# A change to a kernel

A Trainium2 kernel in raw Bass. Each change is traced through the code before it is run; then its result is given, and at the end why.

## The inputs

The reference program's inputs, by name, type and shape:

~~~text
x: float32 [2, 256, 96, 96]
L0_conv_w_a: float32 [9, 256, 3, 3]
L0_conv_w_b: float32 [9, 256, 3, 3]
L0_conv_w_c: float32 [9, 256, 3, 3]
L0_conv_w_d: float32 [9, 256, 3, 3]
L0_conv_w_proj: float32 [256, 1280, 1, 1]
L0_conv_b_proj: float32 [256]
L0_conv_gn_gamma: float32 [256]
L0_conv_gn_beta: float32 [256]
L0_ffn_router_w: float32 [8, 256]
L0_ffn_w1: float32 [8, 256, 256]
L0_ffn_b1: float32 [8, 256]
L0_ffn_w2: float32 [8, 256, 256]
L0_ffn_b2: float32 [8, 256]
~~~

## The kernel

This version passes the check below. Parts that the changes do not touch are left out, as marked.

~~~python
from contextlib import ExitStack
import numpy as np
import concourse.bass as bass
from concourse import mybir
ALU = mybir.AluOpType
ACT = mybir.ActivationFunctionType
AX = mybir.AxisListType
F32 = mybir.dt.float32
F32R = mybir.dt.float32r
F16 = mybir.dt.float16
I32 = mybir.dt.int32
ds = bass.ds
IMAGES, C, H, W = 2, 256, 96, 96
CC = C // 128
PIX = H * W
TOKENS = IMAGES * PIX
DILS = (1, 4, 8, 12)
NB = len(DILS)
PAD = max(DILS)
ROWS = H + 2 * PAD
TAPS = 9
GCOL = 3 * NB * 3 * TAPS
HCOL = NB * 3 * TAPS
FCOL = NB * TAPS
R = 4
T = R * W
GROUPS = H // R
R2 = 12
BATCHES = H // R2
SCALE = 1024.0
LN1_EPS, LN2_EPS, GN_EPS = 1e-6, 1e-5, 1e-5
GN_GROUPS = 32
E = 8
TC = 384
TT = TC // 128
TP = 2 * TT
CPAIRS = PIX // (2 * TC)
PAIRS = IMAGES * CPAIRS
TILES = TOKENS // 128
TOP = 2
S = 256
CAP = TOKENS + S
ETILES = TOKENS * TOP // S + E
XC = C + 4
MARK = C
XROWS = E * CAP + E * S
BIG = 1e30
def shape_constants():
    x = np.arange(W)
    shift = np.zeros((W, 1 + 2 * NB, W), np.float32)
# ... lines 51 to 74 left out
    return {
# ... lines 76 to 82 left out
        "k_order": np.tile(np.arange(E, 0, -1, dtype=np.float32), (128, 1)),
        "k_before": np.stack([np.triu(np.ones((128, 128)), 1), np.ones((128, 128))], 1).astype(np.float16),
        "k_region": np.tile(np.arange(E, dtype=np.float32) * CAP, (128, 1)),
        "k_etiles": np.tile(np.arange(ETILES, dtype=np.float32), (128, 1)),
# ... lines 87 to 89 left out
def build(nc, a):
    with ExitStack() as ctx:
        def sbuf(on, name, shape, dt=F32):
            return on.enter_context(nc.sbuf_tensor(name, shape, dt))
        def psum(on, name, shape, dt=F32):
            return on.enter_context(nc.psum_tensor(name, shape, dt))
        def sem(name):
            return ctx.enter_context(nc.semaphore(name))
        def sems(names):
            return [sem(n) for n in names.split()]
        y_dram = nc.dram_tensor("y_scratch", [IMAGES, 128, CC, PIX], F32).ap()
        res_dram = nc.dram_tensor("res_scratch", [2 * PAIRS, 128, TT * C], F32).ap()
        xs_dram = nc.dram_tensor("expert_in", [XROWS, XC], F32).ap()
        ys_dram = nc.dram_tensor("expert_out", [TOP * TOKENS + 2 * E * S, C], F32).ap()
        wg_dram = nc.dram_tensor("wg_scratch", [2, 128, CC * GCOL], F32).ap()
        wp_dram = nc.dram_tensor("wp_scratch", [2, 128, 5 * CC * C], F32).ap()
# ... lines 106 to 126 left out
        with ExitStack() as r1:
# ... lines 128 to 135 left out
            filt_t = sbuf(r1, "filt_t", [2 * FCOL, PIX], F16)
            with ExitStack() as r2:
                shift = sbuf(r2, "shift", [W, 1 + 2 * NB, W])
                rot = sbuf(r2, "rot", [W, 3, FCOL])
                fa = sbuf(r2, "fa", [W, R2 * FCOL])
                fb = sbuf(r2, "fb", [W, R2 * FCOL])
                fr = sbuf(r2, "fr", [W, 3, R2 * FCOL])
                f16 = sbuf(r2, "f16", [W, R2, 2, FCOL], F16)
                fred = sbuf(r2, "fred", [W, 3, R2 * NB])
        with ExitStack() as r1:
            sel = sbuf(r1, "sel", [2 * FCOL, NB * 3 * 2, W], F16)
            band = sbuf(r1, "band", [W, NB, W], F16)
            wp = sbuf(r1, "wp", [128, 2, 5 * CC, C], F32R)
            bands = sbuf(r1, "bands", [W, 2, 2, 3, T], F16)
            cat_hi = sbuf(r1, "cat_hi", [128, 2, CC, T], F32R)
# ... lines 151 to 215 left out
            o_out = sbuf(r1, "o_out", [128, 2, CC, TC])
        with ExitStack() as r1:
            ps_tok = psum(r1, "ps_tok", [128, 2, R, C])
            ps_ch = psum(r1, "ps_ch", [128, CC, 512])
            ps_g = psum(r1, "ps_g", [128, 2, 512])
        with ExitStack() as r1:
            ps_f = psum(r1, "ps_f", [128, 512])
            ps_ft = psum(r1, "ps_ft", [128, 2, 1024], F16)
        with ExitStack() as r1:
            ps_b = psum(r1, "ps_b", [128, 4, 512])
            ps_o = psum(r1, "ps_o", [128, CC, 512])
            ps_y = psum(r1, "ps_y", [128, CC, 512])
        with ExitStack() as r1:
# ... lines 229 to 242 left out
            "tok_ready mv_done std_done rstd_done nmr_done")
        xn_done, rows_hi_done, rows_lo_done, ch_ready, xc_hi_done, xc_lo_done = sems(
            "xn_done rows_hi_done rows_lo_done ch_ready xc_hi_done xc_lo_done")
        g_ready, g_copied, taps_centre, taps_near, taps_added = sems(
            "g_ready g_copied taps_centre taps_near taps_added")
        wg_loaded, wp_loaded, shift_loaded = sems("wg_loaded wp_loaded shift_loaded")
        f_ready, f_dve, f_sub, f_exp, f_hi_done, f_split, ft_ready, ft_copied = sems(
            "f_ready f_dve f_sub f_exp f_hi_done f_split ft_ready ft_copied")
        bc_ready, masked, out_ready, cat_hi_done, cat_done = sems("bc_ready masked out_ready cat_hi_done cat_done")
        proj_done, y_done, y_seen = sems("proj_done y_done y_seen")
        y_stored = sems("y_stored0 y_stored1")
        gn_dve, gn_act, gn_pe, gn_late = sems("gn_dve gn_act gn_pe gn_late")
        c_loaded = sems("c_loaded00 c_loaded01 c_loaded10 c_loaded11")
        c_relu, c_x1, c_tok, c_mv, c_std, c_rstd, c_nmr, c_lnd = sems(
# ... lines 257 to 263 left out
        e_turned, e_hi_done, e_lo_done, e_used, w_ready, e_first, e_act_done = sems(
            "e_turned e_hi_done e_lo_done e_used w_ready e_first e_act_done")
        h_hi_done, h_lo_done, e_second, e_out_done, e_sent = sems("h_hi_done h_lo_done e_second e_out_done e_sent")
# ... lines 267 to 270 left out
        N_ENG = 5
        sync = nc.sync
        def leave(eng):
            if eng is sync:
                eng.sem_inc(phase_left, 1)
            else:
                eng.drain().then_inc(phase_left, 1)
        def enter(eng, phases):
            eng.wait_ge(phase_left, phases)
            eng.sem_inc(phase_entered, 1)
        def at_value(eng, x):
            return x if isinstance(x, int) else eng.snap(x)
        def three_passes(eng, out, lhs, rhs, start, stop):
            for n, (p, q) in enumerate(((0, 0), (0, 1), (1, 0))):
                mm = eng.matmul(out, lhs[p], rhs[q], start=start and n == 0, stop=stop and n == 2)
            return mm
        N_CONST = 7
        MASKS = GROUPS * NB * 6
        STEPS = GROUPS * (NB + 1)
        CATS = STEPS * CC
        TOP_ENDS = 1
        UNSCALE = 1.0 / (SCALE * SCALE)
        counted = [
            bc_ready, c_based, c_cht, c_either, c_gap, c_lnd, c_lntd, c_mv, c_nmr, c_pick, c_pos, c_ranked, c_relu, c_resd,
            c_routed, c_rstd, c_slotted, c_std, c_tok, c_x1, cat_done, cat_hi_done, ch_ready, e_act_done, e_first,
            e_hi_done, e_lo_done, e_out_done, e_second, e_sent, e_turned, e_used, f_dve, f_exp, f_hi_done, f_ready,
            f_split, f_sub, ft_copied, ft_ready, g_copied, g_ready, h_hi_done, h_lo_done, masked, mv_done, nmr_done,
            o_copied, o_first, o_summed, o_turned, out_ready, proj_done, rows_hi_done, rows_lo_done, rstd_done, std_done,
            taps_added, taps_centre, taps_near, tok_ready, w_ready, wg_loaded, wp_loaded, shift_loaded, xc_hi_done, xc_lo_done,
            xn_done, y_done, y_seen, *c_loaded, *c_stored, *e_loaded, *o_loaded, *o_stored, *x_loaded, *y_stored,
        ]
        def wait(eng, signal, count):
            eng.wait_ge(signal, count + 1)
        def wait_first(eng, signal, count):
            wait(eng, signal, count)
            eng.sem_inc(passed, 1)
        block = ctx.enter_context(nc.Block())
        @block.sync
        def _(sp):
# ... lines 310 to 323 left out
            with sp.Fori(0, IMAGES) as m:
# ... lines 325 to 335 left out
                enter(sp, m * (3 * N_ENG) + 2 * N_ENG)
                sp.dma_start(shift[:], a["k_shift"]).then_inc(shift_loaded, 16)
                sp.dma_start(rot[:], a["k_rot"]).then_inc(shift_loaded, 16)
                leave(sp)
# ... lines 340 to 354 left out
            enter(sp, 7 * N_ENG)
            def load(m, k, v):
                for u in range(2):
                    off, img = at_value(sp, k * (2 * TC) + u * TC), m
                    wait(sp, c_tok, k * 2 + (m * (2 * CPAIRS) + u + 1))
                    sp.dma_start(c_x[:, v, u], x_dram[img, :, :, ds(off, TC)]).then_inc(c_loaded[2 * v + u], 16)
                    sp.dma_start(c_y[:, v, u], y_dram[img, :, :, ds(off, TC)]).then_inc(c_loaded[2 * v + u], 16)
            def store(pair):
                for u in range(2):
                    grp = at_value(sp, pair * 2 + u)
                    wait(sp, c_resd, pair * 2 + (u + 1))
                    sp.dma_start(res_dram[grp], c_res[:, u].rearrange("p k c -> p (k c)")).then_inc(c_stored[u], 16)
            for dst, src in ((same[:], a["k_same"]), (router[:], a["router"]), (order[:], a["k_order"]),
                             (before[:], a["k_before"]), (region[:], a["k_region"]), (etiles[:], a["k_etiles"]),
                             (token[:], a["k_token"])):
                sp.dma_start(dst, src).then_inc(consts_in, 16)
            load(0, 0, 0)
            sp.dma_start(w_stage[:].rearrange("p e c -> p (e c)"), a["w1"]).then_inc(w_loaded, 16)
            for e in range(E):
                sp.dma_start(xs_dram[E * CAP + e * S:E * CAP + (e + 1) * S], a["k_fill"][E + e]).then_inc(zeroed, 16)
            load(0, 1, 1)
            sp.wait_ge(cw_lo, 1)
            sp.dma_start(w_stage[:].rearrange("p e c -> p (e c)"), a["w2"]).then_inc(w_loaded, 16)
            for m in range(IMAGES):
                with sp.Fori(1 - m, CPAIRS // 2) as t:
                    for v in range(2):
                        load(m, t * 2 + v, v)
# ... lines 382 to 396 left out
            with sp.Fori(0, ETILES // 2) as t:
                for u in range(2):
                    row = sp.value_load(etable[0:1, 1, ds(t * 2 + u, 1)], min_val=0, max_val=XROWS - S)
                    wait(sp, e_used, t * 2 + (u + 1))
                    sp.dma_start(e_x[:, u].rearrange("p j c -> p (j c)"),
                                 xs_dram[ds(row, S)].rearrange("(p j) c -> p (j c)", p=128)).then_inc(e_loaded[u], 16)
            leave(sp)
            enter(sp, 9 * N_ENG)
# ... lines 405 to 414 left out
        def _(pe):
# ... lines 416 to 421 left out
            with pe.Fori(0, IMAGES) as m:
# ... lines 423 to 425 left out
                def tokens(k, u):
                    wait(pe, x_loaded[u], m * (8 * GROUPS) + (k - u) * 8 + 16)
                    for r in range(R):
                        for c in range(CC):
                            mm = pe.transpose(ps_tok[0:W, u, r, c * 128:(c + 1) * 128],
                                              x_in[:, u, c, r * W:(r + 1) * W], ident[:])
                    mm.then_inc(tok_ready, 1)
                def channels(k, u):
                    wait(pe, xn_done, at(k) + 1)
                    wait(pe, xc_lo_done, at(k))
                    for r in range(R):
                        for c in range(CC):
                            mm = pe.transpose(ps_ch[:, c, r * W:(r + 1) * W],
                                              xn[:, u, r, c * 128:(c + 1) * 128], ident[0:W, 0:W])
                    mm.then_inc(ch_ready, 1)
                def tap_products(k, u, rows):
                    wait(pe, xc_lo_done, at(k) + 1)
                    for r in rows:
                        wait(pe, g_copied, at(k) * R + (r + 1))
                        for c in range(CC):
                            mm = three_passes(pe, ps_g[0:W, r % 2, 0:GCOL],
                                              [z[:, u, c, r * W:(r + 1) * W] for z in (xc_hi, xc_lo)],
                                              [wg[:, p, c] for p in range(2)], c == 0, c == CC - 1)
                        mm.then_inc(g_ready, 1)
                def step(k, u, first=False, last=False):
                    channels(k, u)
                    if not last:
                        tokens(k + 2, u)
                    if not first:
                        tap_products(k - 1, 1 - u, (2, 3))
                    tap_products(k, u, (0, 1))
# ... lines 457 to 463 left out
                step(GROUPS - 2, 0, last=True)
                step(GROUPS - 1, 1, last=True)
                tap_products(GROUPS - 1, 1, (2, 3))
                leave(pe)
                enter(pe, m * (3 * N_ENG) + 2 * N_ENG)
                wait_first(pe, shift_loaded, m * 32 + 32)
                with pe.Fori(0, BATCHES) as k:
                    n = m * BATCHES + k
                    row = pe.snap(k * R2 + PAD)
                    out = ps_f[0:W, 0:R2 * FCOL].rearrange("p (r b k) -> p r b k", r=R2, b=NB)
                    wait(pe, f_split, n)
                    for b in range(NB):
                        for s, j in enumerate((0, 2)):
                            pe.matmul(out[:, :, b, :], shift[:, 1 + 2 * b + s], taps[:, ds(row, R2), b, j, :],
                                      start=(b == 0 and s == 0), stop=False, skip_group_check=True)
                    mm = pe.matmul(out, shift[:, 0], taps[:, ds(row, R2), :, 1, :], start=False, stop=True,
                                   skip_group_check=True)
                    mm.then_inc(f_ready, 1)
                    wait(pe, f_split, n + 1)
                    wait(pe, ft_copied, n)
                    for r in range(R2):
                        mm = pe.transpose(ps_ft[0:2 * FCOL, r // 6, (r % 6) * W:(r % 6 + 1) * W],
                                          f16[:, r].rearrange("p a f -> p (a f)"), ident16[:, 0])
                    mm.then_inc(ft_ready, 1)
                leave(pe)
                enter(pe, m * (3 * N_ENG) + 3 * N_ENG)
                wait(pe, wp_loaded, m * 64 + 64)
                def broadcast(g, b, parts):
                    for n in parts:
                        k = (g * NB + b) * 6 + n
                        wait(pe, masked, m * MASKS + (k + 1))
                        pe.matmul(ps_b[0:W, k % 4, 0:T], sel[:, b * 6 + n], filt_t[:, g * T:(g + 1) * T],
                                  start=True, stop=True).then_inc(bc_ready, 1)
                def branch(g, b, chunks):
                    if b < NB:
                        wait(pe, masked, m * MASKS + ((g * NB + b) * 6 + 6 + 4))
                    for c in chunks:
                        k = (g * (NB + 1) + b) * 2 + c
                        wait(pe, cat_done, m * CATS + (k + 1))
                        for r in range(R):
# ... lines 504 to 510 left out
                            for n, (src, p, rhs) in enumerate(todo):
                                mm = pe.matmul(ps_o[:, c, r * W:(r + 1) * W], rows16[:, src, p, c * 128:(c + 1) * 128],
                                               rhs, start=n == 0, stop=n == len(todo) - 1)
                        mm.then_inc(out_ready, 1)
                def project(g, b):
                    s = g * (NB + 1) + b
# ... lines 517 to 520 left out
                    for o in range(CC):
                        for c in range(CC):
                            mm = three_passes(pe, ps_y[:, o, 0:T],
                                              [wp[:, p, blk * CC + c, o * 128:(o + 1) * 128] for p in range(2)],
                                              [z[:, s % 2, c] for z in (cat_hi, cat_lo)],
                                              b == 0 and c == 0, b == NB and c == CC - 1)
                    mm.then_inc(proj_done, 1)
                broadcast(0, 0, range(6))
                for g in range(GROUPS):
# ... lines 530 to 548 left out
            pe.wait_ge(gn_dve, 1)
            pe.matmul(ps_p[:, 0:4], same[:], gn_mv[:, :, 0], start=True, stop=True).then_inc(gn_pe, 1)
            pe.wait_ge(gn_dve, 4)
            pe.matmul(ps_r[:, 0:4], same[:], gn_tmp[:, 2], start=True, stop=True).then_inc(gn_pe, 1)
            def rank(pair):
                wait(pe, c_either, pair + 1)
                pe.matmul(ps_p[:, 0:(TP + 1) * E], before[:, 0], either[:].rearrange("p t e -> p (t e)"),
                          start=True, stop=False, skip_group_check=True)
                for k in range(TP):
                    pe.matmul(ps_p[:, (k + 1) * E:(TP + 1) * E].rearrange("p (t e) -> p t e", e=E), before[:, 1],
                              either[:, k:k + 1].broadcast_to([128, TP - k, E]),
                              start=False, stop=False, skip_group_check=True)
                pe.matmul(ps_p[:, 0:(TP + 1) * E].rearrange("p (t e) -> p t e", e=E), before[:, 1],
                          either[:, TP:TP + 1].broadcast_to([128, TP + 1, E]),
                          start=False, stop=True, skip_group_check=True).then_inc(c_ranked, 1)
            def turn(pair, v, first=False):
                for u in range(2):
                    wait(pe, c_x1, pair * 2 + (u + 1))
                    if not first:
                        wait(pe, c_resd, pair * 2 + (u - 1))
                    for k in range(TT):
                        for c in range(CC):
                            mm = pe.transpose(ps_ct[:, u, k, c * 128:(c + 1) * 128],
                                              c_x[:, v % 2, u, c, k * 128:(k + 1) * 128], ident[:])
                    mm.then_inc(c_tok, 1)
# ... lines 574 to 592 left out
            def step(pair, v):
                turn(pair, v)
                rank(pair - 3)
                route(pair - 1, (v + 3) % 4)
# ... lines 597 to 611 left out
            def turn_in(n, u):
                wait(pe, e_loaded[u], (n - u) * 8 + 16)
                for j in range(S // 128):
                    for c in range(CC):
                        mm = pe.transpose(ps_x[:, u, c, j * 128:(j + 1) * 128], e_x[:, u, j, c * 128:(c + 1) * 128],
                                          ident[:])
                mm.then_inc(e_turned, 1)
            def first_product(n, u):
                wait(pe, e_lo_done, n + 1)
                wait(pe, w_ready, n + 1)
                for f in range(CC):
                    for c in range(CC):
                        mm = three_passes(pe, ps_1[:, u, f], [w1_now[:, u, p, c, f * 128:(f + 1) * 128] for p in range(2)],
                                          [z[:, u, c] for z in (e_hi, e_lo)], c == 0, c == CC - 1)
                mm.then_inc(e_first, 1)
            def second_product(n, u):
                e = pe.value_load(etable[0:1, 0, ds(n, 1)], min_val=0, max_val=E - 1)
                wait(pe, h_lo_done, n + 1)
                for j in range(S // 128):
                    for f in range(CC):
                        mm = three_passes(pe, ps_2[:, u, j], [z[:, u, f, j * 128:(j + 1) * 128] for z in (h_hi, h_lo)],
                                          [w2[:, ds(e, 1), p, f * C:(f + 1) * C].rearrange("p o f -> p (o f)")
                                           for p in range(2)], f == 0, f == CC - 1)
                mm.then_inc(e_second, 1)
# ... lines 636 to 655 left out
            with pe.Fori(0, PAIRS) as t:
                for u in range(2):
                    wait(pe, o_summed, t * 2 + (u + 3))
                    wait(pe, o_copied, t * 2 + (u + 1))
                    for k in range(TT):
                        for c in range(CC):
                            mm = pe.transpose(ps_t[:, u, c, k * 128:(k + 1) * 128],
                                              o_sum[:, u, k, c * 128:(c + 1) * 128], ident[:])
                    mm.then_inc(o_turned, 1)
        @block.scalar
        def _(act):
            act.sem_inc(g_copied, 2)
            act.sem_inc(o_copied, 2)
            act.wait_ge(consts_in, 16 * N_CONST)
            act.activation(wg_split[:, 0], wg_stage[:], ACT.Copy).then_inc(w_hi_done, 1)
            act.activation(wp_split[:, 0], wp_stage[:], ACT.Copy).then_inc(w_hi_done, 1)
            leave(act)
            with act.Fori(0, IMAGES) as m:
                enter(act, m * (3 * N_ENG) + N_ENG)
                at = lambda k: m * GROUPS + k
                def deviation(k, u):
                    wait(act, mv_done, at(k) + 1)
                    act.activation(std[0:W, u], mv[0:W, u, :, 1], ACT.Sqrt, bias=eps[0:W, 0:1]).then_inc(std_done, 1)
                def normalise(k, u, rows, wait_rows=True):
                    wait(act, nmr_done, at(k) + 1)
                    if wait_rows:
                        wait(act, rows_lo_done, at(k) - 1)
                    for r in rows:
                        last = act.activation(xn[:, u, r], ps_tok[0:W, u, r], ACT.Identity,
                                              bias=nmr[0:W, u, r:r + 1], scale=rstd[0:W, u, r:r + 1])
                    if R - 1 in rows:
                        last.then_inc(xn_done, 1)
                def keep_products(k, u, rows):
                    wait(act, taps_added, at(k))
                    for r in rows:
                        wait(act, g_ready, at(k) * R + (r + 1))
                        act.activation(g_rows[:, u, r].rearrange("p i b k -> p (i b k)"),
                                       ps_g[0:W, r % 2, 0:GCOL], ACT.Copy).then_inc(g_copied, 1)
                def step(k, u, first=False, last=0):
                    wait(act, ch_ready, at(k) + 1)
                    act.activation(xc_hi[:, u], ps_ch[:, :, 0:T], ACT.Copy).then_inc(xc_hi_done, 1)
                    if last < 2:
                        normalise(k + 1, 1 - u, (0, 1), not first)
# ... lines 699 to 714 left out
                        step(t * 2 + u, u)
                step(GROUPS - 2, 0, last=1)
                step(GROUPS - 1, 1, last=2)
                keep_products(GROUPS - 1, 1, (2, 3))
                leave(act)
                enter(act, m * (3 * N_ENG) + 2 * N_ENG)
                with act.Fori(0, BATCHES) as k:
                    n = m * BATCHES + k
                    col = act.snap(k * (R2 * W))
                    col2 = act.snap(k * (R2 * W) + R2 * W // 2)
                    wait(act, f_sub, n + 1)
                    act.activation(fb[:], fa[:], ACT.Exp).then_inc(f_exp, 1)
                    wait(act, ft_ready, n + 1)
                    act.activation(filt_t[:, ds(col, R2 * W // 2)], ps_ft[0:2 * FCOL, 0, 0:R2 * W // 2], ACT.Copy)
                    act.activation(filt_t[:, ds(col2, R2 * W // 2)], ps_ft[0:2 * FCOL, 1, 0:R2 * W // 2],
                                   ACT.Copy).then_inc(ft_copied, 1)
                leave(act)
                enter(act, m * (3 * N_ENG) + 3 * N_ENG)
                with act.Fori(0, GROUPS // 2) as t:
                    for u in range(2):
                        for b in range(NB + 1):
                            s = u * (NB + 1) + b
# ... lines 737 to 753 left out
            def relu(pair, v):
                for u in range(2):
                    at = [at_value(act, pair * CC + c) for c in range(CC)]
                    wait_first(act, c_loaded[v % 2 * 2 + u], (pair - v % 2) * 16 + 32)
                    for c in range(CC):
                        last = act.activation(c_y[:, v % 2, u, c], c_y[:, v % 2, u, c], ACT.Relu,
                                              bias=pair_bias[:].rearrange("p n c -> p (n c)")[:, ds(at[c], 1)],
                                              scale=pair_scale[:].rearrange("p n c -> p (n c)")[:, ds(at[c], 1)])
                    last.then_inc(c_relu, 1)
            def to_route(pair, u):
                wait(act, c_cht, pair * 2 + (u + 1))
                act.activation(c_lnt[:, u], ps_cc[:, :, 0:TC], ACT.Copy).then_inc(c_lntd, 1)
            def norm(pair, v, route=True):
                if route:
                    to_route(pair - 1, 0)
# ... lines 769 to 780 left out
            def weights_hi(k, w):
                act.wait_ge(w_loaded, 16 * (k + 1))
                act.activation(w[:, :, 0], w_stage[:], ACT.Copy).then_inc(cw_hi, 1)
            def step(pair, v):
                relu(pair + 1, v + 1)
                norm(pair, v)
# ... lines 787 to 804 left out
            def input_hi(n, u):
                wait(act, e_turned, n + 1)
                act.activation(e_hi[:, u], ps_x[:, u], ACT.Copy).then_inc(e_hi_done, 1)
            def hidden(n, u):
                wait(act, e_first, n + 1)
                for f in range(CC):
                    last = act.activation(e_act[:, u, f], ps_1[:, u, f], ACT.Gelu, bias=b1_now[:, u, f:f + 1])
                last.then_inc(e_act_done, 1)
                wait(act, e_act_done, n + 1)
                act.activation(h_hi[:, u], e_act[:, u], ACT.Copy).then_inc(h_hi_done, 1)
# ... lines 815 to 836 left out
        def _(dve):
# ... lines 838 to 845 left out
            for k, (stage, split) in enumerate(((wg_stage, wg_split), (wp_stage, wp_split))):
                dve.wait_ge(w_hi_done, k + 1)
                dve.tensor_tensor(split[:, 1], stage[:], split[:, 0].bitcast(F32), ALU.subtract).then_inc(w_lo_done, 1)
            leave(dve)
            with dve.Fori(0, IMAGES) as m:
                enter(dve, m * (3 * N_ENG) + N_ENG)
                at = lambda k: m * GROUPS + k
                def statistics(k, u):
                    wait(dve, tok_ready, at(k) + 3)
                    for r in range(R):
                        dve.bn_stats(stats[0:W, u, r], ps_tok[0:W, u, r])
                    dve.drain()
                    for r in range(R):
                        last = dve.bn_aggr(mv[0:W, u, r], stats[0:W, u, r])
                    last.then_inc(mv_done, 1)
                def factors(k, u):
                    wait(dve, std_done, at(k) + 1)
                    dve.reciprocal(rstd[0:W, u], std[0:W, u]).then_inc(rstd_done, 1)
                    wait(dve, rstd_done, at(k) + 1)
                    dve.scalar_tensor_tensor(out=nmr[0:W, u], in0=mv[0:W, u, :, 0], scalar=-1.0, in1=rstd[0:W, u],
                                             op0=ALU.mult, op1=ALU.mult).then_inc(nmr_done, 1)
                def step(k, u, last=False):
                    row = at_value(dve, k * R)
                    wait(dve, xn_done, at(k) + 1)
# ... lines 870 to 872 left out
                    dve.tensor_tensor(xc_lo[:, u], ps_ch[:, :, 0:T], xc_hi[:, u].bitcast(F32),
                                      ALU.subtract).then_inc(xc_lo_done, 1)
                    if not last:
                        statistics(k + 2, u)
# ... lines 877 to 892 left out
                step(GROUPS - 2, 0, True)
                step(GROUPS - 1, 1, True)
                leave(dve)
                enter(dve, m * (3 * N_ENG) + 2 * N_ENG)
                nine = lambda z: z.rearrange("p (g k) -> p g k", k=TAPS)
                wait_first(dve, shift_loaded, m * 32 + 32)
                with dve.Fori(0, BATCHES) as k:
                    n = m * BATCHES + k
                    base = dve.snap(n * 7)
                    wait(dve, f_ready, n + 1)
                    logit = nine(ps_f[0:W, 0:R2 * FCOL])
                    dve.tensor_reduce(fred[:, 0], logit, AX.X, ALU.max).then_inc(f_dve, 1)
                    wait(dve, f_dve, base + 1)
                    dve.tensor_tensor(nine(fa[:]), logit, fred[:, 0].unsqueeze(2).broadcast_to([W, R2 * NB, TAPS]),
                                      ALU.subtract).then_inc(f_sub, 1)
                    wait(dve, f_exp, n + 1)
                    dve.tensor_reduce(fred[:, 1], nine(fb[:]), AX.X, ALU.add).then_inc(f_dve, 1)
                    wait(dve, f_dve, base + 2)
                    dve.reciprocal(fred[:, 2], fred[:, 1]).then_inc(f_dve, 1)
                    wait(dve, f_dve, base + 3)
                    dve.scalar_tensor_tensor(out=nine(fa[:]), in0=nine(fb[:]), scalar=SCALE,
                                             in1=fred[:, 2].unsqueeze(2).broadcast_to([W, R2 * NB, TAPS]),
                                             op0=ALU.mult, op1=ALU.mult).then_inc(f_dve, 1)
                    wait(dve, f_dve, base + 4)
                    for j in range(3):
                        tap = fa[:].rearrange("p (r g j) -> p r g j", r=R2, j=3)[:, :, :, j:j + 1]
                        last = dve.tensor_tensor(
                            fr[:, j].rearrange("p (r g j) -> p r g j", r=R2, j=3),
                            tap.broadcast_to([W, R2, NB * 3, 3]),
                            rot[:, j].rearrange("p (r g j) -> p r g j", r=1, j=3).broadcast_to([W, R2, NB * 3, 3]), ALU.mult)
                    last.then_inc(f_dve, 1)
                    wait(dve, f_dve, base + 5)
                    dve.tensor_tensor(fa[:], fr[:, 0], fr[:, 1], ALU.add).then_inc(f_dve, 1)
                    wait(dve, f_dve, base + 6)
                    dve.tensor_tensor(fb[:], fa[:], fr[:, 2], ALU.add).then_inc(f_dve, 1)
                    wait(dve, f_dve, base + 7)
                    flat = fb[:].rearrange("p (r f) -> p r f", r=R2)
                    dve.tensor_copy(f16[:, :, 0], flat).then_inc(f_hi_done, 1)
                    wait(dve, f_hi_done, n + 1)
                    dve.tensor_tensor(f16[:, :, 1], flat, f16[:, :, 0], ALU.subtract).then_inc(f_split, 1)
                leave(dve)
                enter(dve, m * (3 * N_ENG) + 3 * N_ENG)
                wait_first(dve, wp_loaded, m * 64 + 64)
                def mask(t, u, b, parts):
                    k = (u * NB + b) * 6
                    s = u * (NB + 1) + b
                    prev = s - 2 if b >= 2 else s - 3
                    wait(dve, out_ready, m * CATS + t * (4 * NB + 4) + max(2 * prev + 2, 0))
                    for part in parts:
                        i, p = part // 2, part % 2
                        n = k + part
                        wait(dve, bc_ready, m * MASKS + t * (12 * NB) + (n + 1))
                        dve.tensor_tensor(bands[:, b % 2, p, i].rearrange("p (r w) -> p r w", r=R),
                                          ps_b[0:W, n % 4, 0:T].rearrange("p (r w) -> p r w", r=R),
                                          band[:, b:b + 1].broadcast_to([W, R, W]), ALU.mult).then_inc(masked, 1)
                def split(t, u, b, chunks):
                    for c in chunks:
                        s = u * (NB + 1) + b
                        wait(dve, cat_hi_done, m * CATS + t * (4 * NB + 4) + (2 * s + c + 1))
                        dve.scalar_tensor_tensor(out=cat_lo[:, s % 2, c], in0=ps_o[:, c, 0:T], scalar=UNSCALE,
                                                 in1=cat_hi[:, s % 2, c].bitcast(F32),
                                                 op0=ALU.mult, op1=ALU.subtract).then_inc(cat_done, 1)
                def group(t, u, more):
                    for b in range(NB):
# ... lines 957 to 986 left out
            dve.wait_ge(gn_pe, 1)
            dve.tensor_tensor(gn_tmp[:, 0], gn_mv[:, :, 0], ps_p[:, 0:4], ALU.subtract).then_inc(gn_dve, 1)
            dve.wait_ge(gn_dve, 2)
            dve.tensor_tensor(gn_tmp[:, 1], gn_tmp[:, 0], gn_tmp[:, 0], ALU.mult).then_inc(gn_dve, 1)
# ... lines 991 to 994 left out
            dve.wait_ge(gn_act, 1)
            dve.reciprocal(gn_tmp[:, 5], gn_tmp[:, 4]).then_inc(gn_dve, 1)
            dve.wait_ge(gn_dve, 6)
            gamma = gn_par[:, 1:2].broadcast_to([128, IMAGES, CC])
# ... lines 999 to 1014 left out
            N_PICK = 12
            def compare(pair):
                tile = at_value(dve, pair * TP)
                logits = ps_r[:, 0:TP * E].rearrange("p (t e) -> p t e", e=E)
                wait(dve, c_routed, pair + 1)
                dve.tensor_reduce(largest[:, 0], logits, AX.X, ALU.max).then_inc(c_gap, 1)
                wait(dve, c_gap, pair * 2 + 1)
                dve.tensor_tensor(gap[:, ds(tile, TP)], logits, every(largest[:, 0]), ALU.subtract).then_inc(c_gap, 1)
# ... lines 1023 to 1025 left out
                def step(ins):
                    ins.then_inc(c_pick, 1)
                    count[0] += 1
                    wait(dve, c_pick, pair * N_PICK + count[0])
# ... lines 1030 to 1069 left out
            def residual(pair, v):
                for u in range(2):
                    wait(dve, c_relu, pair * 2 + (u + 1))
                    x = c_x[:, v % 2, u]
                    dve.tensor_tensor(x, x, c_y[:, v % 2, u], ALU.add).then_inc(c_x1, 1)
# ... lines 1075 to 1091 left out
            def keep(pair, v, stored=True):
                for u in range(2):
                    wait(dve, c_lnd, pair * 2 + (u + 1))
                    if stored:
                        wait(dve, c_stored[u], pair * 16)
                    dve.tensor_tensor(c_res[:, u], ps_ct[:, u, 0:TT], c_ln[:, v, u, :, 0:C], ALU.add).then_inc(c_resd, 1)
            def weights_lo(k, w):
                dve.wait_ge(cw_hi, k + 1)
                dve.tensor_tensor(w[:, :, 1], w_stage[:], w[:, :, 0].bitcast(F32), ALU.subtract).then_inc(cw_lo, 1)
            def step(pair, v, last=False):
                statistics(pair)
                compare(pair - 2)
                place(pair - 3, (v + 1) % 4)
                if not last:
                    residual(pair + 1, v + 1)
                keep(pair, v)
                choose(pair - 2)
# ... lines 1109 to 1134 left out
            def step(ins):
                ins.then_inc(top_dve, 1)
                steps[0] += 1
                dve.wait_ge(top_dve, steps[0])
# ... lines 1139 to 1174 left out
            def input_lo(n, u):
                at = at_value(dve, n)
                wait(dve, e_hi_done, n + 1)
                dve.tensor_tensor(e_lo[:, u], ps_x[:, u], e_hi[:, u].bitcast(F32), ALU.subtract).then_inc(e_lo_done, 1)
                dve.scalar_tensor_tensor(out=e_dest[:, ds(at, 1)], in0=e_x[:, u:u + 1, :, MARK], scalar=erank[:, ds(at, 1)],
                                         in1=e_x[:, u:u + 1, :, MARK + 1], op0=ALU.is_gt, op1=ALU.add).then_inc(e_used, 1)
            def weights(n, u):
                e = dve.value_load(etable[0:1, 0, ds(n, 1)], min_val=0, max_val=E - 1)
                if not isinstance(n, int) or n > 1:
                    wait(dve, e_act_done, n - 1)
                dve.tensor_copy(b1_now[:, u:u + 1], b1[:, ds(e, 1)])
                dve.tensor_copy(w1_now[:, u:u + 1].rearrange("p u a c f -> p u (a c f)"),
                                w1[:, ds(e, 1)].rearrange("p e a c -> p e (a c)")).then_inc(w_ready, 1)
            def hidden_lo(n, u):
                wait(dve, h_hi_done, n + 1)
                dve.tensor_tensor(h_lo[:, u], e_act[:, u], h_hi[:, u].bitcast(F32), ALU.subtract).then_inc(h_lo_done, 1)
            def output(n, u):
                e = dve.value_load(etable[0:1, 0, ds(n, 1)], min_val=0, max_val=E - 1)
                at = at_value(dve, n)
                wait(dve, e_sent, n + 1)
                wait(dve, e_used, n + 3)
                dve.tensor_copy(dest[:, u:u + 1], e_dest[:, ds(at, 1)])
                wait(dve, e_second, n + 1)
                dve.tensor_tensor(e_out[:, u], ps_2[:, u], b2[:, ds(e, 1)].broadcast_to([128, S // 128, C]),
                                  ALU.add).then_inc(e_out_done, 1)
# ... lines 1200 to 1242 left out
        def _(pool):
# ... lines 1244 to 1256 left out
                        def add(i, b, nb):
                            d = DILS[b] if i != 1 else 0
                            row = pool.snap(t * (2 * R) + (u * R + PAD - (i - 1) * d))
                            at = flat[:, ds(row, R), b * wide:(b + nb) * wide]
                            return pool.tensor_tensor(at, at, g_rows[:, u, :, i, b:b + nb].rearrange("p r b k -> p r (b k)"),
                                                      ALU.add)
# ... lines 1263 to 1291 left out
            def send(n, u, sent):
                wait_first(pool, e_out_done, n + 1)
                for j in range(S // 128):
                    at = dest[:, u, j:j + 1]
                    pool.indirect_dma_start(out=ys_dram, out_offset=bass.IndirectOffsetOnAxis(ap=at, axis=0),
                                            in_=e_out[:, u, j], in_offset=None).then_inc(e_scattered[u], 16)
                    if j == 0 and sent is not None:
                        pool.wait_ge(e_scattered[1 - u], sent)
                        pool.sem_inc(e_sent, 1)
            BATCH = 16 * (S // 128)
# ... lines 1302 to 1309 left out
_INS = [
# ... lines 1311 to 1323 left out
def kernel(**inputs):
# ... lines 1325 to 1333 left out
    for name, array in given.items():
        arrays[f"in_{name}"] = array
        aps[name] = nc.dram_tensor(f"in_{name}", array.shape, _mybir.dt.from_np(array.dtype), kind="ExternalInput").ap()
    aps["out"] = nc.dram_tensor("out_0", (IMAGES, C, H, W), F32, kind="ExternalOutput").ap()
# ... lines 1338 to 1341 left out
~~~

## The check

Each version is built for the chip and then run in the instruction-level simulator with its race detector on. The run must end, and the outputs must be finite and agree with the reference within bounds. A version can fail by a data race, a semaphore race, a deadlock, NaN or inf, wrong values, a read of memory that it has not written, or a refusal by the build. The simulator fills memory that was never written with NaN and refuses most reads of bytes that still belong to an earlier tile.

## Change 1, to the kernel above

~~~diff
--- before.py
+++ after.py
@@ -139,9 +139,11 @@
                 rot = sbuf(r2, "rot", [W, 3, FCOL])
                 fa = sbuf(r2, "fa", [W, R2 * FCOL])
                 fb = sbuf(r2, "fb", [W, R2 * FCOL])
+                f_low = sbuf(r2, "f_low", [W, 2, R2 * FCOL])
+                f_pow = sbuf(r2, "f_pow", [W, 2, R2 * FCOL])
                 fr = sbuf(r2, "fr", [W, 3, R2 * FCOL])
                 f16 = sbuf(r2, "f16", [W, R2, 2, FCOL], F16)
-                fred = sbuf(r2, "fred", [W, 3, R2 * NB])
+                fred = sbuf(r2, "fred", [W, 4, R2 * NB])
         with ExitStack() as r1:
             sel = sbuf(r1, "sel", [2 * FCOL, NB * 3 * 2, W], F16)
             band = sbuf(r1, "band", [W, NB, W], F16)
@@ -219,7 +221,7 @@
             ps_ch = psum(r1, "ps_ch", [128, CC, 512])
             ps_g = psum(r1, "ps_g", [128, 2, 512])
         with ExitStack() as r1:
-            ps_f = psum(r1, "ps_f", [128, 512])
+            ps_f = psum(r1, "ps_f", [128, 2, 512])
             ps_ft = psum(r1, "ps_ft", [128, 2, 1024], F16)
         with ExitStack() as r1:
             ps_b = psum(r1, "ps_b", [128, 4, 512])
@@ -246,8 +248,8 @@
         g_ready, g_copied, taps_centre, taps_near, taps_added = sems(
             "g_ready g_copied taps_centre taps_near taps_added")
         wg_loaded, wp_loaded, shift_loaded = sems("wg_loaded wp_loaded shift_loaded")
-        f_ready, f_dve, f_sub, f_exp, f_hi_done, f_split, ft_ready, ft_copied = sems(
-            "f_ready f_dve f_sub f_exp f_hi_done f_split ft_ready ft_copied")
+        f_ready, f_max, f_dve, f_sub, f_exp, f_hi_done, f_split, ft_ready, ft_copied = sems(
+            "f_ready f_max f_dve f_sub f_exp f_hi_done f_split ft_ready ft_copied")
         bc_ready, masked, out_ready, cat_hi_done, cat_done = sems("bc_ready masked out_ready cat_hi_done cat_done")
         proj_done, y_done, y_seen = sems("proj_done y_done y_seen")
         y_stored = sems("y_stored0 y_stored1")
@@ -293,7 +295,7 @@
         counted = [
             bc_ready, c_based, c_cht, c_either, c_gap, c_lnd, c_lntd, c_mv, c_nmr, c_pick, c_pos, c_ranked, c_relu, c_resd,
             c_routed, c_rstd, c_slotted, c_std, c_tok, c_x1, cat_done, cat_hi_done, ch_ready, e_act_done, e_first,
-            e_hi_done, e_lo_done, e_out_done, e_second, e_sent, e_turned, e_used, f_dve, f_exp, f_hi_done, f_ready,
+            e_hi_done, e_lo_done, e_out_done, e_second, e_sent, e_turned, e_used, f_dve, f_max, f_exp, f_hi_done, f_ready,
             f_split, f_sub, ft_copied, ft_ready, g_copied, g_ready, h_hi_done, h_lo_done, masked, mv_done, nmr_done,
             o_copied, o_first, o_summed, o_turned, out_ready, proj_done, rows_hi_done, rows_lo_done, rstd_done, std_done,
             taps_added, taps_centre, taps_near, tok_ready, w_ready, wg_loaded, wp_loaded, shift_loaded, xc_hi_done, xc_lo_done,
@@ -369,10 +371,10 @@
                              (token[:], a["k_token"])):
                 sp.dma_start(dst, src).then_inc(consts_in, 16)
             load(0, 0, 0)
+            load(0, 1, 1)
             sp.dma_start(w_stage[:].rearrange("p e c -> p (e c)"), a["w1"]).then_inc(w_loaded, 16)
             for e in range(E):
                 sp.dma_start(xs_dram[E * CAP + e * S:E * CAP + (e + 1) * S], a["k_fill"][E + e]).then_inc(zeroed, 16)
-            load(0, 1, 1)
             sp.wait_ge(cw_lo, 1)
             sp.dma_start(w_stage[:].rearrange("p e c -> p (e c)"), a["w2"]).then_inc(w_loaded, 16)
             for m in range(IMAGES):
@@ -467,24 +469,32 @@
                 leave(pe)
                 enter(pe, m * (3 * N_ENG) + 2 * N_ENG)
                 wait_first(pe, shift_loaded, m * 32 + 32)
-                with pe.Fori(0, BATCHES) as k:
-                    n = m * BATCHES + k
-                    row = pe.snap(k * R2 + PAD)
-                    out = ps_f[0:W, 0:R2 * FCOL].rearrange("p (r b k) -> p r b k", r=R2, b=NB)
-                    wait(pe, f_split, n)
+                done = lambda k: m * BATCHES + k
+                def logits(k, u):
+                    row = at_value(pe, k * R2 + PAD)
+                    out = ps_f[0:W, u, 0:R2 * FCOL].rearrange("p (r b k) -> p r b k", r=R2, b=NB)
+                    wait(pe, f_sub, 0 if isinstance(k, int) and k < 2 else done(k) - 1)
                     for b in range(NB):
                         for s, j in enumerate((0, 2)):
                             pe.matmul(out[:, :, b, :], shift[:, 1 + 2 * b + s], taps[:, ds(row, R2), b, j, :],
                                       start=(b == 0 and s == 0), stop=False, skip_group_check=True)
-                    mm = pe.matmul(out, shift[:, 0], taps[:, ds(row, R2), :, 1, :], start=False, stop=True,
-                                   skip_group_check=True)
-                    mm.then_inc(f_ready, 1)
-                    wait(pe, f_split, n + 1)
-                    wait(pe, ft_copied, n)
+                    pe.matmul(out, shift[:, 0], taps[:, ds(row, R2), :, 1, :], start=False, stop=True,
+                              skip_group_check=True).then_inc(f_ready, 1)
+                def turn(k):
+                    wait(pe, f_split, done(k) + 1)
+                    wait(pe, ft_copied, done(k))
                     for r in range(R2):
                         mm = pe.transpose(ps_ft[0:2 * FCOL, r // 6, (r % 6) * W:(r % 6 + 1) * W],
                                           f16[:, r].rearrange("p a f -> p (a f)"), ident16[:, 0])
                     mm.then_inc(ft_ready, 1)
+                logits(0, 0)
+                logits(1, 1)
+                turn(0)
+                with pe.Fori(0, BATCHES // 2 - 1) as t:
+                    for v in range(2):
+                        logits(t * 2 + (v + 2), v)
+                        turn(t * 2 + (v + 1))
+                turn(BATCHES - 1)
                 leave(pe)
                 enter(pe, m * (3 * N_ENG) + 3 * N_ENG)
                 wait(pe, wp_loaded, m * 64 + 64)
@@ -718,16 +728,24 @@
                 keep_products(GROUPS - 1, 1, (2, 3))
                 leave(act)
                 enter(act, m * (3 * N_ENG) + 2 * N_ENG)
-                with act.Fori(0, BATCHES) as k:
-                    n = m * BATCHES + k
-                    col = act.snap(k * (R2 * W))
-                    col2 = act.snap(k * (R2 * W) + R2 * W // 2)
-                    wait(act, f_sub, n + 1)
-                    act.activation(fb[:], fa[:], ACT.Exp).then_inc(f_exp, 1)
-                    wait(act, ft_ready, n + 1)
-                    act.activation(filt_t[:, ds(col, R2 * W // 2)], ps_ft[0:2 * FCOL, 0, 0:R2 * W // 2], ACT.Copy)
-                    act.activation(filt_t[:, ds(col2, R2 * W // 2)], ps_ft[0:2 * FCOL, 1, 0:R2 * W // 2],
-                                   ACT.Copy).then_inc(ft_copied, 1)
+                done = lambda k: m * BATCHES + k
+                def exponentials(k, u):
+                    wait(act, f_sub, done(k) + 1)
+                    act.activation(f_pow[:, u], f_low[:, u], ACT.Exp).then_inc(f_exp, 1)
+                def keep_filters(k):
+                    cols = [at_value(act, k * (R2 * W) + h * (R2 * W // 2)) for h in range(2)]
+                    wait_first(act, ft_ready, done(k) + 1)
+                    for h, col in enumerate(cols):
+                        last = act.activation(filt_t[:, ds(col, R2 * W // 2)], ps_ft[0:2 * FCOL, h, 0:R2 * W // 2], ACT.Copy)
+                    last.then_inc(ft_copied, 1)
+                exponentials(0, 0)
+                with act.Fori(0, BATCHES // 2 - 1) as t:
+                    for v in range(2):
+                        exponentials(t * 2 + (v + 1), 1 - v)
+                        keep_filters(t * 2 + v)
+                exponentials(BATCHES - 1, 1)
+                keep_filters(BATCHES - 2)
+                keep_filters(BATCHES - 1)
                 leave(act)
                 enter(act, m * (3 * N_ENG) + 3 * N_ENG)
                 with act.Fori(0, GROUPS // 2) as t:
@@ -896,24 +914,25 @@
                 enter(dve, m * (3 * N_ENG) + 2 * N_ENG)
                 nine = lambda z: z.rearrange("p (g k) -> p g k", k=TAPS)
                 wait_first(dve, shift_loaded, m * 32 + 32)
-                with dve.Fori(0, BATCHES) as k:
-                    n = m * BATCHES + k
-                    base = dve.snap(n * 7)
-                    wait(dve, f_ready, n + 1)
-                    logit = nine(ps_f[0:W, 0:R2 * FCOL])
-                    dve.tensor_reduce(fred[:, 0], logit, AX.X, ALU.max).then_inc(f_dve, 1)
+                done = lambda k: m * BATCHES + k
+                def lower(k, u):
+                    wait(dve, f_ready, done(k) + 1)
+                    logit = nine(ps_f[0:W, u, 0:R2 * FCOL])
+                    dve.tensor_reduce(fred[:, 0], logit, AX.X, ALU.max).then_inc(f_max, 1)
+                    wait(dve, f_max, done(k) + 1)
+                    dve.tensor_tensor(nine(f_low[:, u]), logit, fred[:, 0].unsqueeze(2).broadcast_to([W, R2 * NB, TAPS]),
+                                      ALU.subtract).then_inc(f_sub, 1)
+                def weights(k, u):
+                    base = at_value(dve, done(k) * 6)
+                    wait(dve, f_exp, done(k) + 1)
+                    dve.tensor_reduce(fred[:, 1], nine(f_pow[:, u]), AX.X, ALU.add).then_inc(f_dve, 1)
                     wait(dve, f_dve, base + 1)
-                    dve.tensor_tensor(nine(fa[:]), logit, fred[:, 0].unsqueeze(2).broadcast_to([W, R2 * NB, TAPS]),
-                                      ALU.subtract).then_inc(f_sub, 1)
-                    wait(dve, f_exp, n + 1)
-                    dve.tensor_reduce(fred[:, 1], nine(fb[:]), AX.X, ALU.add).then_inc(f_dve, 1)
+                    dve.reciprocal(fred[:, 2], fred[:, 1]).then_inc(f_dve, 1)
                     wait(dve, f_dve, base + 2)
-                    dve.reciprocal(fred[:, 2], fred[:, 1]).then_inc(f_dve, 1)
-                    wait(dve, f_dve, base + 3)
-                    dve.scalar_tensor_tensor(out=nine(fa[:]), in0=nine(fb[:]), scalar=SCALE,
+                    dve.scalar_tensor_tensor(out=nine(fa[:]), in0=nine(f_pow[:, u]), scalar=SCALE,
                                              in1=fred[:, 2].unsqueeze(2).broadcast_to([W, R2 * NB, TAPS]),
                                              op0=ALU.mult, op1=ALU.mult).then_inc(f_dve, 1)
-                    wait(dve, f_dve, base + 4)
+                    wait(dve, f_dve, base + 3)
                     for j in range(3):
                         tap = fa[:].rearrange("p (r g j) -> p r g j", r=R2, j=3)[:, :, :, j:j + 1]
                         last = dve.tensor_tensor(
@@ -921,15 +940,24 @@
                             tap.broadcast_to([W, R2, NB * 3, 3]),
                             rot[:, j].rearrange("p (r g j) -> p r g j", r=1, j=3).broadcast_to([W, R2, NB * 3, 3]), ALU.mult)
                     last.then_inc(f_dve, 1)
+                    wait(dve, f_dve, base + 4)
+                    dve.tensor_tensor(fa[:], fr[:, 0], fr[:, 1], ALU.add).then_inc(f_dve, 1)
                     wait(dve, f_dve, base + 5)
-                    dve.tensor_tensor(fa[:], fr[:, 0], fr[:, 1], ALU.add).then_inc(f_dve, 1)
+                    dve.tensor_tensor(fb[:], fa[:], fr[:, 2], ALU.add).then_inc(f_dve, 1)
                     wait(dve, f_dve, base + 6)
-                    dve.tensor_tensor(fb[:], fa[:], fr[:, 2], ALU.add).then_inc(f_dve, 1)
-                    wait(dve, f_dve, base + 7)
+                    wait(dve, ft_ready, done(k))
                     flat = fb[:].rearrange("p (r f) -> p r f", r=R2)
                     dve.tensor_copy(f16[:, :, 0], flat).then_inc(f_hi_done, 1)
-                    wait(dve, f_hi_done, n + 1)
+                    wait(dve, f_hi_done, done(k) + 1)
                     dve.tensor_tensor(f16[:, :, 1], flat, f16[:, :, 0], ALU.subtract).then_inc(f_split, 1)
+                lower(0, 0)
+                with dve.Fori(0, BATCHES // 2 - 1) as t:
+                    for v in range(2):
+                        lower(t * 2 + (v + 1), 1 - v)
+                        weights(t * 2 + v, v)
+                lower(BATCHES - 1, 1)
+                weights(BATCHES - 2, 0)
+                weights(BATCHES - 1, 1)
                 leave(dve)
                 enter(dve, m * (3 * N_ENG) + 3 * N_ENG)
                 wait_first(dve, wp_loaded, m * 64 + 64)
~~~

### Trace

1. The hunks, in the diff's order.
 - SBUF: new `f_low` and `f_pow`, each `[W, 2, 432]` F32, and `fred` grows from 3 to 4 slots.
 - PSUM: `ps_f` grows from one 2 KiB bank to two.
 - Semaphores: `f_max` is created and put in `counted`.
 - Sync queue: `load(0, 1, 1)` moves ahead of the `w1` and `k_fill` transfers.
 - Tensor engine: the filter loop becomes `logits` and `turn`, skewed by one batch.
 - Scalar engine: the loop becomes `exponentials` and `keep_filters`.
 - Vector engine: the loop becomes `lower` and `weights`; `f_dve` goes from 7 to 6 counts per batch, and a wait on `ft_ready` is added.

2. Space. `f_low` and `f_pow` take 2·432·4 = 3456 bytes each per partition, and `fred` gains 48·4 = 192, so the growth is 7104 bytes. The full total cannot be formed, since the region's other buffers are left out. They are entered after `filt_t` on `r2`, so `filt_t` keeps its address. In PSUM, `ps_f` holds 2 banks and `ps_ft` holds 2·1024·2 bytes = 2 banks, 4 of 8.

3. The moved load. `load` waits on `c_tok` for `k * 2 + (u + 1)`: counts 1 and 2 for pair 0, 3 and 4 for pair 1. Could the earlier place hang? The formula for pair 0 already needs counts before any turn could follow its load, so the semaphore must be primed. A two-slot buffer with this formula implies a priming of 4, which also meets 3 and 4, though the priming line is left out. In the old order nothing between the two loads waits or feeds `c_tok` except through pair 0, so the move adds no dependency on `w1` or the fill. Each slot and half keeps its own `c_loaded` semaphore, and the transfers have separate destinations.

4. Trips, with BATCHES = 8 and three loop trips.
 - Tensor engine: L0, L1, T0; then L2, T1, L3, T2; L4, T3, L5, T4; L6, T5, L7, T6; then T7.
 - Scalar engine: E0; E1, K0, E2, K1; E3, K2, E4, K3; E5, K4, E6, K5; then E7, K6, K7.
 - Vector engine: lower0; lower1, W0, lower2, W1; lower3, W2, lower4, W3; lower5, W4, lower6, W5; then lower7, W6, W7.
 Every batch occurs once in each, and the slot is k mod 2 throughout: `logits(t*2+(v+2), v)`, `lower(t*2+(v+1), 1-v)`, `weights(t*2+v, v)`.

5. Is there a cycle? W_k needs E_k and T_(k-1). T_(k-1) needs W_(k-1) and K_(k-2), and stands behind L_k. L_k needs lower_(k-2). K_(k-2) stands behind E_(k-1), which needs lower_(k-1), and that precedes W_(k-2) on its queue. For k = 2: W2 needs E2 (after lower2, K0) and T1 (after L2, W1, K0). All run backwards. At the end W7 needs T6, which needs W6 and K5. No cycle remains.

6. Logit banks. `logits(2)` waits `f_sub` at `done(2) - 1` = m·8 + 1, which is lower0's subtract, the last reader of bank 0. `logits(7)` waits m·8 + 6, which is lower5's. For k of 0 or 1 the count is 0; `leave` and `enter` separate image 1 from image 0's readers. Each batch's first matmul has `start=True`, and the Trainium skill's PSUM page gives the zero region as one 2 KiB bank, so the other slot's accumulation is untouched. The vector engine reads one bank while the tensor engine fills the other.

7. `f_low[:, 0]` is rewritten by lower2 after E0 read it: W0 waits `f_exp` at `done(0) + 1` ahead of lower2. `f_pow[:, 0]` is rewritten by E2 after `f_sub` of lower2, which follows W0, whose last read of that slot was waited for through `f_dve` at base + 3. The same holds for slot 1 with E7: lower7 follows W5.

8. `f_dve` counts: sum 1, reciprocal 2, scaling 3, the third rotation product 4, first add 5, second add 6. The waits are base + 1 to base + 6 with `base` = `done(k) * 6`, so batch 7 of image 1 ends at 96. `f_max` has one increment per batch and a wait at `done(k) + 1`. Each producer is one engine in order.

9. `f16` is overwritten by W_k only after `wait(dve, ft_ready, done(k))`, which is T_(k-1) complete. `ps_ft` is overwritten by T_k after `ft_copied` at `done(k)`, K_(k-1) complete. The old loop obtained the first order through `ft_copied` and `f_ready`; the new wait replaces it.

10. Can `fb` be overwritten while the previous split reads it? For W1 after W0: lower2 waits on L2, which stands after T0's wait on `f_split`. W6 to W7 have no `lower` between them. There the first `f_dve` wait in W7 covers a later instruction on the same FIFO engine, and `b1_now` is already published in that manner by `w_ready`. `fa`, `fr` and `fred[:, 1]`, `fred[:, 2]` are last read before the waits at base + 2 to base + 6.

11. `fred[:, 0]` remains one slot although two batches are in progress and a fourth slot was allotted that nothing uses. Elsewhere a `weights` with completed waits stands between two `lower` calls. At the start, lower0's subtract reads `fred[:, 0]` and lower1's reduce writes it, and the only wait between is `f_ready` of L1, which needs nothing from lower0. Is this a race? Both are on the vector engine. The skill's VectorE page says that a read-after-write there is unsafe, but this is write-after-read: the subtract is issued first on a strict FIFO and streams its input ahead of the reduce's output. No value can change that way. A detector that demands a semaphore even here would report it, so this is the weakest place, and it is open rather than closed by a wait.

12. Operands. Vector and scalar engines read PSUM, with one PSUM input per instruction, and write SBUF F32; `filt_t` stays F16 in SBUF. `f_low`, `f_pow` and `fred` are fully written before reading. `wait_first` in `keep_filters` only adds to `passed`, which no printed line waits on. `at_value` returns plain integers for batches 6 and 7 and snaps otherwise.

13. Forecast. No deadlock, count or bank fault follows from the printed lines. The riskiest new access is lower1's write of `fred[:, 0]` after lower0's read, held only by the vector engine's FIFO order; the other reuse lines are closed by `f_exp`, `f_sub` and `ft_ready`. A pass is somewhat more likely, with a data race at `fred[:, 0]` the chief alternative.

Verdict before the run: it passes the check (chance of passing: 57 in 100).

### Result

The version failed with a data race.

~~~text
RaceCondition: Single-core race (core 0)
WRITE(fred) without proper synchronization with prior op READ(fred) which is DVE instruction #391, but this WRITE is only synchronized with DVE instructions through #390.
Prior Instruction I-15516 : DVE TensorTensor wait:S[f_max]>=R[DVE_tmp_15511] out=[dt.float32@f_low_set:[[864, 96], [1, 432]]] in=[dt.float32@ps_f_set:[[1024, 96], [1, 432]], dt.float32@fred_set:[[192, 96], [1, 48], [0, 9]]] op=AluOpType.subtract  update:S[f_sub]++1
Current Instruction I-15531 : DVE TensorReduce wait:S[f_ready]>=R[DVE_tmp_15528] out=[dt.float32@fred_set:[[192, 96], [1, 48]]] in=[dt.float32@ps_f_set+512:[[1024, 96], [9, 48], [1, 9]]] op=AluOpType.max axis=AxisListType.X  update:S[f_max]++1
~~~

## Trying a fix

Step 11 names the pair: #391 is batch 0's subtract reading `fred[:, 0]`, I-15531 batch 1's reduce writing it, synchronized only through #390, likely batch 0's reduce. Indexing `fred` by `3 * u` uses the idle fourth slot and keeps the lookahead.

~~~diff
--- before.py
+++ after.py
@@ -919,7 +919,7 @@
                     wait(dve, f_ready, done(k) + 1)
                     logit = nine(ps_f[0:W, u, 0:R2 * FCOL])
-                    dve.tensor_reduce(fred[:, 0], logit, AX.X, ALU.max).then_inc(f_max, 1)
+                    dve.tensor_reduce(fred[:, 3 * u], logit, AX.X, ALU.max).then_inc(f_max, 1)
                     wait(dve, f_max, done(k) + 1)
-                    dve.tensor_tensor(nine(f_low[:, u]), logit, fred[:, 0].unsqueeze(2).broadcast_to([W, R2 * NB, TAPS]),
+                    dve.tensor_tensor(nine(f_low[:, u]), logit, fred[:, 3 * u].unsqueeze(2).broadcast_to([W, R2 * NB, TAPS]),
                                       ALU.subtract).then_inc(f_sub, 1)
                 def weights(k, u):
~~~

Batches 0 and 1 now use slots 0 and 3. Each reuse of a slot is two batches later, after the `f_exp` wait in `weights`, and that exponential had waited for the earlier subtract's `f_sub`. No count or space total changes. In the last two batches, the `f_dve` wait at `base + 1` also covers the previous read of `fb`. The remaining risk is a later fault in a left-out part, or in the moved load. Chance of passing: 88 in 100.

The patched version passed the check.

The pass confirms that alternating slots 0 and 3 of `fred` close the reported pair; the patched version was not run on a chip. The patch cures the reuse with no added wait, keeps the lookahead, and gives up only the idle fourth slot. That #390 is batch 0's reduce stays a likely reading. The moved `load(0, 1, 1)` passed along with the rest and is not proven alone. No other printed place needs the same mend.

## Why change 1 failed

The rule comes from the message: between two compute instructions of the vector engine, a write needs a wait or an explicit drain that covers the earlier read, even though both are on the same engine. A wait on `f_max` covers the vector queue only through the reduce, not through the subtract that follows it.

In the original kernel, `wait(pe, f_split, n)` ahead of the logit matmuls put the next reduce behind the whole previous batch.

Harm on a chip is unclear. The Trainium skill's VectorE page measures stale read-after-write without a wait and says that an unheld instruction starts earlier; this pair is a write after a read.

The trace in hindsight. Step 11 found the exact pair, then excused it: "the subtract is issued first on a strict FIFO and streams its input ahead of the reduce's output". That let issue order stand in for a wait covering the read. Step 13 then forecast a pass with the place left open.

The printed code was enough. Between batch 0's subtract and batch 1's reduce, the only vector-engine wait is `wait(dve, f_ready, done(k) + 1)`, and for k below 2 `logits` waits on `f_sub` only for count 0. The check runs with a race detector on, and the kernel puts waits between dependent instructions of one engine, such as `wait(dve, f_max, done(k) + 1)`. The unused fourth slot of `fred`, which step 11 noticed, also pointed there.

Steps 6 to 8 recount correctly: `f_sub` for batch 2 covers `lower(0, 0)`, and 16 batches of 6 end at 96. Step 10's order, through waits on later vector instructions, stands in the patched version too and was not reported.

Two side remarks are off without bearing on the race. Step 9 credits `ft_copied` with the old order of `f16`, but `wait(pe, ft_copied, n)` came after batch n's `f_split`; of the two it names, only `f_ready`, whose matmul follows the earlier transposes on the queue, gave that order. Step 12 says that `at_value` returns plain integers for batches 6 and 7. That holds in `keep_filters`; in `logits` the plain integers are batches 0 and 1, and `base` in `weights` contains the loop value `m` and is snapped for every batch.

To carry over. When a loop is skewed so that one stage runs twice before the next stage's waits, check every scratch slot which that stage reads and rewrites for a wait covering the earlier read. For this race detector, in-order issue on the vector engine does not replace that wait.
